# Banded linear attention plus int4 and LoRA FFN with layernorms

A Trainium2 kernel in raw Bass, and a series of changes to it. Each change is traced through the code, then its result is given.

The kernel splits each of four 1024-token sequences into two units of 512 tokens, so eight units pass through a software pipeline written separately for each engine. DVE and Pool compute the first normalisation; ACT and DVE write the normalised tiles, and PE transposes them, forms banded scores, mixes tokens and computes the attention and FFN outputs in eight PSUM banks. ACT moves PSUM results to SBUF and takes the sums of squares, DVE masks scores and applies the second normalisation, and Pool adds both branches into `res_out`, which the sync engine stores. Counting semaphores order the work: each producer adds to a count, and each consumer in the pipeline waits for a value derived from its unit or batch number. A prologue prepares combined weights, including the int4 quantisation, while the first units are already under way.

## The reference

~~~python
import numpy as np
import jax
import jax.numpy as jnp
def _softmax(x, axis=-1):
    return jax.nn.softmax(x, axis=axis)
def _gelu(x):
    return jax.nn.gelu(x, approximate=True)
def _silu(x):
    return jax.nn.silu(x)
def _sigmoid(x):
    return jax.nn.sigmoid(x)
def _layernorm(x, axis=-1, eps=1e-05):
    m = jnp.mean(x, axis=axis, keepdims=True)
    v = jnp.var(x, axis=axis, keepdims=True)
    return (x - m) / jnp.sqrt(v + eps)
def _scatter_add(tgt, idx, src, axis=0):
    return tgt.at[idx].add(src)
def _segment_sum(src, seg, n):
    return jax.ops.segment_sum(src, seg, n)
kernel_name = 'mk_prb_d1_jaxref_r8_5249ec'
def setup_inputs(seed: int=0):
    np.random.seed(seed)
    _w = jnp.asarray
    def _L0_attn_setup():
        import jax, jax.numpy as jnp
        import numpy as np
        N_EMBD = 128
        BLOCK_SIZE = 256
        ATTN_SPAN = 32
        LN_EPS = 1e-05
        def _band_mask(T, span, dtype):
            ones = jnp.ones((T, T), dtype=dtype)
            return jnp.tril(ones, 0) * (1.0 - jnp.tril(ones, -span))
        def _layer_norm(h, w, b):
            mu = jnp.mean(h, axis=-1, keepdims=True)
            var = jnp.var(h, axis=-1, keepdims=True)
            return (h - mu) * jax.lax.rsqrt(var + LN_EPS) * w + b
        key = jax.random.key(seed)
        k_x, k_w, k_b, k_lw = jax.random.split(key, 4)
        B, T, C = (4, BLOCK_SIZE, N_EMBD)
        x = jax.random.normal(k_x, (B, T, C), dtype=jnp.float32)
        lim = 1.0 / np.sqrt(C)
        W_qkv = jax.random.uniform(k_w, (C, 3 * C), minval=-lim, maxval=lim, dtype=jnp.float32)
        b_qkv = jax.random.uniform(k_b, (3 * C,), minval=-lim, maxval=lim, dtype=jnp.float32)
        ln_w = jnp.ones((C,), dtype=jnp.float32)
        ln_b = jnp.zeros((C,), dtype=jnp.float32)
        return {'x': x, 'W_qkv': W_qkv, 'b_qkv': b_qkv, 'ln_w': ln_w, 'ln_b': ln_b}
    _L0_attn_in = _L0_attn_setup()
    def _L0_ffn_setup():
        import jax, jax.numpy as jnp
        import numpy as np
        INT4_QMAX = 7.0
        def simulate_quantize_int4(w):
            scale = jnp.max(jnp.abs(w)) / INT4_QMAX
            q = jnp.clip(jnp.round(w / scale), -8.0, 7.0)
            return q * scale
        key = jax.random.key(seed)
        k_x, k_w, k_bias, k_a, k_b = jax.random.split(key, 5)
        d_in, features, rank = (128, 128, 16)
        x = jax.random.normal(k_x, (4, 1024, d_in), dtype=jnp.float32)
        kernel = jax.random.normal(k_w, (d_in, features), dtype=jnp.float32)
        bias = jax.random.normal(k_bias, (features,), dtype=jnp.float32)
        a = jax.random.normal(k_a, (d_in, rank), dtype=jnp.float32) * (1.0 / np.sqrt(d_in))
        b = jax.random.normal(k_b, (rank, features), dtype=jnp.float32) * 0.01
        return {'x': x, 'kernel': kernel, 'bias': bias, 'a': a, 'b': b}
    _L0_ffn_in = _L0_ffn_setup()
    _d = {'L0_attn_x': _L0_attn_in['x'], 'L0_attn_W_qkv': _L0_attn_in['W_qkv'], 'L0_attn_b_qkv': _L0_attn_in['b_qkv'], 'L0_attn_ln_w': _L0_attn_in['ln_w'], 'L0_attn_ln_b': _L0_attn_in['ln_b'], 'L0_ffn_kernel': _L0_ffn_in['kernel'], 'L0_ffn_bias': _L0_ffn_in['bias'], 'L0_ffn_a': _L0_ffn_in['a'], 'L0_ffn_b': _L0_ffn_in['b']}
    _x0 = _d['L0_attn_x']
    _d['L0_attn_x'] = jax.random.normal(jax.random.fold_in(jax.random.key(seed), 1), (4, 1024, 128), dtype=_x0.dtype)
    del _x0
    return _d
def reference(L0_attn_x, L0_attn_W_qkv, L0_attn_b_qkv, L0_attn_ln_w, L0_attn_ln_b, L0_ffn_kernel, L0_ffn_bias, L0_ffn_a, L0_ffn_b):
    def _L0_attn_ref(x, W_qkv, b_qkv, ln_w, ln_b):
        import jax, jax.numpy as jnp
        import numpy as np
        N_EMBD = 128
        BLOCK_SIZE = 256
        ATTN_SPAN = 32
        LN_EPS = 1e-05
        def _band_mask(T, span, dtype):
            ones = jnp.ones((T, T), dtype=dtype)
            return jnp.tril(ones, 0) * (1.0 - jnp.tril(ones, -span))
        def _layer_norm(h, w, b):
            mu = jnp.mean(h, axis=-1, keepdims=True)
            var = jnp.var(h, axis=-1, keepdims=True)
            return (h - mu) * jax.lax.rsqrt(var + LN_EPS) * w + b
        B, T, C = x.shape
        qkv = x @ W_qkv + b_qkv
        q, k, v = jnp.split(qkv, 3, axis=-1)
        scale = np.sqrt(C * ATTN_SPAN).astype(np.float32)
        scores = jnp.einsum('bid,bjd->bij', q, k) / scale
        scores = scores * _band_mask(T, ATTN_SPAN, x.dtype)[None, :, :]
        out = jnp.einsum('bij,bjd->bid', scores, v)
        return _layer_norm(out, ln_w, ln_b)
    def _L0_ffn_ref(x, kernel, bias, a, b):
        import jax, jax.numpy as jnp
        import numpy as np
        INT4_QMAX = 7.0
        def simulate_quantize_int4(w):
            scale = jnp.max(jnp.abs(w)) / INT4_QMAX
            q = jnp.clip(jnp.round(w / scale), -8.0, 7.0)
            return q * scale
        w = simulate_quantize_int4(kernel)
        y = jnp.einsum('bsd,df->bsf', x, w) + bias
        lora = jnp.einsum('bsr,rf->bsf', jnp.einsum('bsd,dr->bsr', x, a), b)
        return y + lora
    x = L0_attn_x
    xn = _layernorm(x, axis=-1)
    x = x + _L0_attn_ref(xn, L0_attn_W_qkv, L0_attn_b_qkv, L0_attn_ln_w, L0_attn_ln_b) + _L0_ffn_ref(xn, L0_ffn_kernel, L0_ffn_bias, L0_ffn_a, L0_ffn_b)
    return x
_drawn_inputs = setup_inputs
def setup_inputs(seed=0):
    import zlib
    import numpy as np
    out = dict(_drawn_inputs(seed))
    spreads = {'L0_attn_ln_w': (1.0, 0.6), 'L0_attn_ln_b': (0.0, 0.8)}
    factors = {'L0_attn_b_qkv': 4.042, 'L0_ffn_a': 8.0, 'L0_ffn_b': 8.0}
    for name, (base, spread) in spreads.items():
        noise = np.random.default_rng([zlib.crc32(name.encode()), seed]).standard_normal(out[name].shape)
        drawn = base * np.exp(spread * noise) if base else spread * noise
        out[name] = jnp.asarray(drawn.astype(out[name].dtype))
    for name, factor in factors.items():
        out[name] = (out[name] * factor).astype(out[name].dtype)
    return out
~~~

## The kernel

This version passes the check below.

~~~python
import concourse.bass as bass
from concourse import mybir
from contextlib import ExitStack
F32 = mybir.dt.float32
I32 = mybir.dt.int32
ALU = mybir.AluOpType
ACT = mybir.ActivationFunctionType
AX = mybir.AxisListType
def band_block_kernel(nc, x, w_qkv, b_qkv, ln_w, ln_b, w_ffn, bias_ffn, lora_a, lora_b, out):
    C = 128
    B, T, _ = x.shape
    TILES = 4
    UTOK = TILES * C
    HALFU = TILES // 2
    HEAD = 3
    UNITS = T // UTOK
    SPAN = 32
    REACH = C + SPAN
    HALF = C // 2
    RANK = lora_a.shape[1]
    EPS = 1e-5
    SCORE_SCALE = 1.0 / float(C * SPAN) ** 0.5
    QMAX = 7.0
    ROUND = 12582912.0
    TOP12 = -4096
    WARM = (10, 0, 0)
    assert UNITS == 2 and x.shape[2] == C
    x_v = x.rearrange("b (u k p) c -> b u p k c", u=UNITS, p=C)
    out_v = out.rearrange("b (u k p) c -> b u p k c", u=UNITS, p=C)
    with ExitStack() as ctx:
        def sb(name, shape, dt=F32):
            return ctx.enter_context(nc.sbuf_tensor(name, shape, dt))
        def pb(name, shape=(128, 512)):
            return ctx.enter_context(nc.psum_tensor(name, list(shape), F32))
        def sem(name):
            return ctx.enter_context(nc.semaphore(name))
        wqkv_sb = sb("wqkv_sb", [C, 3 * C])
        bqkv_row = sb("bqkv_row", [1, 3 * C])
        bias_rows = sb("bias_rows", [2, C])
        wf_raw = sb("wf_raw", [C, C])
        a_sb = sb("a_sb", [C, RANK])
        b_sb = sb("b_sb", [RANK, C])
        lnw_b = sb("lnw_b", [C, C])
        ident = sb("ident", [C, C])
        centre = sb("centre", [C, C])
        ones = sb("ones", [C, C])
        inv_rows = sb("inv_rows", [2, C])
        mask = sb("mask", [C, REACH])
        minus_half = sb("minus_half", [C, TILES])
        eps_col = sb("eps_col", [C, TILES])
        qkvT = sb("qkvT", [C, 3 * C])
        warm_out = sb("warm_out", [C, 1])
        g_sb = sb("g_sb", [C, C])
        wv_sb = sb("wv_sb", [C, C])
        aT_sb = sb("aT_sb", [RANK, C])
        wf_sb = sb("wf_sb", [C, C])
        small = sb("small", [C, 12])
        amax, gmax, q0, e7a, e7, scale, rscale, nrscale, sc_hi, sc_lo = (small[:, n:n + 1] for n in range(10))
        dmax = sb("dmax", [C, C])
        quo = sb("quo", [C, C])
        quo_hi = sb("quo_hi", [C, C])
        quo_lo = sb("quo_lo", [C, C])
        res = sb("res", [C, 4, C])
        quo2 = sb("quo2", [C, C])
        qint = sb("qint", [C, C])
        qclip = sb("qclip", [C, C])
        wq4 = sb("wq4", [C, C])
        x_sb = sb("x_sb", [C, B * UNITS * TILES, C])
        stats = [sb(f"stats{h}", [C, TILES, 6]) for h in range(2)]
        meanvar = [sb(f"meanvar{h}", [C, TILES, 2]) for h in range(2)]
        vareps = [sb(f"vareps{h}", [C, TILES]) for h in range(2)]
        rstd = [sb(f"rstd{h}", [C, TILES]) for h in range(2)]
        mr = [sb(f"mr{h}", [C, TILES]) for h in range(2)]
        shift = [sb(f"shift{h}", [C, TILES]) for h in range(2)]
        xt = [sb(f"xt{h}", [C, TILES, C]) for h in range(2)]
        xt_carry = sb("xt_carry", [C, C])
        xtT = [sb(f"xtT{h}", [C, UTOK]) for h in range(2)]
        zT = [sb(f"zT{h}", [C, UTOK]) for h in range(2)]
        sm = [sb(f"sm{h}", [C, TILES, REACH]) for h in range(2)]
        sxT = [sb(f"sxT{h}", [C, UTOK]) for h in range(2)]
        sq_junk = sb("sq_junk", [C, TILES, C])
        ssq = [sb(f"ssq{h}", [C, TILES]) for h in range(2)]
        vareps2 = [sb(f"vareps2{h}", [C, TILES]) for h in range(2)]
        rstd2 = [sb(f"rstd2{h}", [C, TILES]) for h in range(2)]
        att = [sb(f"att{h}", [C, TILES, C]) for h in range(2)]
        xy = [sb(f"xy{h}", [C, TILES, C]) for h in range(2)]
        res_out = [sb(f"res_out{h}", [C, TILES, C]) for h in range(2)]
        w_ps = pb("w_ps")
        xT_ps = pb("xT_ps")
        z_ps = pb("z_ps")
        s_ps = [pb(f"s_ps{n}") for n in range(2)]
        sx_ps = pb("sx_ps")
        o_ps = [pb("o_ps"), w_ps]
        y_ps = pb("y_ps")
        wqkv_in, bqkv_in, biasf_in, lnb_in, wf_in, a_in, b_in, lnw_in = (
            sem(n) for n in ("wqkv_in", "bqkv_in", "biasf_in", "lnb_in", "wf_in", "a_in", "b_in", "lnw_in"))
        x_first_in = sem("x_first_in")
        x_in = [sem(f"x_in{h}") for h in range(2)]
        stored = [sem(f"stored{h}") for h in range(2)]
        ones_set = sem("ones_set")
        ident_set = sem("ident_set")
        centre_set = sem("centre_set")
        mask_set = sem("mask_set")
        pool_chain = sem("pool_chain")
        s_ps_zeroed = sem("s_ps_zeroed")
        qkvT_done = sem("qkvT_done")
        qkvT_ready = sem("qkvT_ready")
        aT_done = sem("aT_done")
        aT_ready = sem("aT_ready")
        g_done = sem("g_done")
        g_ready = sem("g_ready")
        wv_done = sem("wv_done")
        wv_ready = sem("wv_ready")
        dmax_ready = sem("dmax_ready")
        gmax_done = sem("gmax_done")
        dve_chain = sem("dve_chain")
        wq4_ready = sem("wq4_ready")
        wf_done = sem("wf_done")
        wf_ready = sem("wf_ready")
        bn_done = sem("bn_done")
        stats_ready = sem("stats_ready")
        vareps_chain = sem("vareps_chain")
        rstd_ready = sem("rstd_ready")
        shift_chain = sem("shift_chain")
        shift_ready = sem("shift_ready")
        xt_head_ready = sem("xt_head_ready")
        xt_tail_ready = sem("xt_tail_ready")
        carry_ready = sem("carry_ready")
        xT_done = sem("xT_done")
        xtT_ready = sem("xtT_ready")
        z_done = sem("z_done")
        zT_ready = sem("zT_ready")
        s_done = sem("s_done")
        sm_ready = sem("sm_ready")
        sx_done = sem("sx_done")
        sxT_ready = sem("sxT_ready")
        o_done = sem("o_done")
        ssq_ready = sem("ssq_ready")
        rstd2_chain = sem("rstd2_chain")
        rstd2_ready = sem("rstd2_ready")
        att_ready = sem("att_ready")
        y_done = sem("y_done")
        xy_ready = sem("xy_ready")
        res_ready = [sem(f"res_ready{h}") for h in range(2)]
        def unit_of_x(i, h, k, count=1):
            first = (2 * i + h) * TILES + k
            if isinstance(first, int):
                return x_sb[:, first:first + count, :]
            return x_sb[:, bass.ds(first, count), :]
        block = ctx.enter_context(nc.Block())
        @block.sync
        def _(sp):
            for h in range(UNITS):
                sp.sem_inc(stored[h], 16)
            sp.dma_start(x_sb[:, 0:HALFU, :], x_v[0, 0, :, 0:HALFU, :]).then_inc(x_first_in, 16)
            sp.dma_start(x_sb[:, HALFU:TILES, :], x_v[0, 0, :, HALFU:TILES, :]).then_inc(x_in[0], 16)
            sp.dma_start(bqkv_row[:, :], b_qkv.rearrange("(a n) -> a n", a=1)).then_inc(bqkv_in, 16)
            sp.dma_start(x_sb[:, TILES:2 * TILES, :], x_v[0, 1]).then_inc(x_in[1], 16)
            sp.dma_start(a_sb[:, :], lora_a).then_inc(a_in, 16)
            sp.wait_ge(x_in[0], 16)
            sp.dma_start(x_sb[:, 2 * TILES:3 * TILES, :], x_v[1, 0]).then_inc(x_in[0], 16)
            sp.dma_start(b_sb[:, :], lora_b).then_inc(b_in, 16)
            sp.dma_start(bias_rows[0:1, :], bias_ffn.rearrange("(a n) -> a n", a=1)).then_inc(biasf_in, 16)
            sp.dma_start(bias_rows[1:2, :], ln_b.rearrange("(a n) -> a n", a=1)).then_inc(lnb_in, 16)
            sp.wait_ge(x_in[1], 16)
            sp.dma_start(x_sb[:, 3 * TILES:4 * TILES, :], x_v[1, 1]).then_inc(x_in[1], 16)
            sp.dma_start(lnw_b[:, :], ln_w.rearrange("(a n) -> a n", a=1).to_broadcast([C, C])).then_inc(lnw_in, 16)
            with sp.Fori(2, B) as i:
                for h in range(UNITS):
                    sp.wait_ge(x_in[h], 16 * i)
                    sp.dma_start(x_sb[:, bass.ds((2 * i + h) * TILES, TILES), :], x_v[i, h]).then_inc(x_in[h], 16)
            with sp.Fori(0, B) as i:
                for h in range(UNITS):
                    sp.wait_ge(res_ready[h], i + 1)
                    sp.dma_start(out_v[i, h], res_out[h][:, :, :]).then_inc(stored[h], 16)
            for h in range(UNITS):
                sp.wait_ge(stored[h], 16 * (B + 1))
        @block.gpsimd
        def _(pool):
            nc.gpsimd.memset(ones[:, :], 1.0).then_inc(ones_set, 1)
            nc.gpsimd.memset(centre[:, :], -1.0 / C)
            nc.gpsimd.memset(inv_rows[:, :], 1.0 / C)
            nc.gpsimd.memset(ident[:, :], 0.0)
            nc.gpsimd.memset(minus_half[:, :], -0.5)
            nc.gpsimd.memset(eps_col[:, :], EPS)
            nc.gpsimd.memset(mask[:, :], 1.0).then_inc(pool_chain, 1)
            pool.wait_ge(pool_chain, 1)
            nc.gpsimd.affine_select(out=centre[:, :], in_=centre[:, :], compare_op=ALU.not_equal,
                                    fill=1.0 - 1.0 / C, base=0, pattern=[[-1, C]],
                                    channel_multiplier=1).then_inc(centre_set, 1)
            nc.gpsimd.affine_select(out=ident[:, :], in_=ident[:, :], compare_op=ALU.not_equal, fill=1.0,
                                    base=0, pattern=[[-1, C]], channel_multiplier=1).then_inc(ident_set, 1)
            nc.gpsimd.affine_select(out=mask[:, :], in_=mask[:, :], compare_op=ALU.is_ge, fill=0.0,
                                    base=0, pattern=[[1, REACH]], channel_multiplier=-1).then_inc(pool_chain, 1)
            pool.wait_ge(pool_chain, 2)
            nc.gpsimd.affine_select(out=mask[:, :], in_=mask[:, :], compare_op=ALU.is_ge, fill=0.0,
                                    base=SPAN - 1, pattern=[[-1, REACH]],
                                    channel_multiplier=1).then_inc(mask_set, 1)
            def inverse_deviation(i, h):
                u = 2 * i + h
                pool.wait_ge(stats_ready, u + 1)
                if not isinstance(u, int) or u >= 2:
                    pool.wait_ge(xt_head_ready, u - 1)
                nc.gpsimd.tensor_tensor(vareps[h][:, :], meanvar[h][:, :, 1], eps_col[:, :],
                                        ALU.add).then_inc(vareps_chain, 1)
                pool.wait_ge(vareps_chain, u + 1)
                nc.gpsimd.tensor_tensor(rstd[h][:, :], vareps[h][:, :], minus_half[:, :],
                                        ALU.pow).then_inc(rstd_ready, 1)
            def second_norm(i, h):
                u = 2 * i + h
                pool.wait_ge(ssq_ready, u + 1)
                nc.gpsimd.tensor_tensor(vareps2[h][:, :], ssq[h][:, :], eps_col[:, :],
                                        ALU.add).then_inc(rstd2_chain, 1)
                pool.wait_ge(rstd2_chain, u + 1)
                nc.gpsimd.tensor_tensor(rstd2[h][:, :], vareps2[h][:, :], minus_half[:, :],
                                        ALU.pow).then_inc(rstd2_ready, 1)
            def finish(i, h):
                u = 2 * i + h
                pool.wait_ge(att_ready, u + 1)
                pool.wait_ge(xy_ready, u + 1)
                pool.wait_ge(stored[h], 16 * (i + 1))
                nc.gpsimd.tensor_tensor(res_out[h][:, :, :], att[h][:, :, :], xy[h][:, :, :],
                                        ALU.add).then_inc(res_ready[h], 1)
            for u in range(3):
                inverse_deviation(u // 2, u % 2)
            with pool.Fori(0, B - 2) as i:
                for h in range(UNITS):
                    inverse_deviation(*((i + 1, 1), (i + 2, 0))[h])
                    second_norm(i, h)
                    finish(i, h)
            for u in range(2 * (B - 2), 2 * B):
                if u == 2 * (B - 2):
                    inverse_deviation(B - 1, 1)
                second_norm(u // 2, u % 2)
                finish(u // 2, u % 2)
        @block.scalar
        def _(act):
            act.dma_start(wqkv_sb[:, :], w_qkv).then_inc(wqkv_in, 16)
            act.dma_start(wf_raw[:, :], w_ffn).then_inc(wf_in, 16)
            act.wait_ge(ones_set, 1)
            nc.scalar.activation(warm_out[:, :], ones[:, 0:1], ACT.Square)
            def evacuate_xT(i, h):
                act.wait_ge(xT_done, 2 * i + h + 1)
                nc.scalar.activation(xtT[h][:, :], xT_ps[:, :], ACT.Copy).then_inc(xtT_ready, 1)
            def evacuate_z(i, h):
                act.wait_ge(z_done, 2 * i + h + 1)
                nc.scalar.activation(zT[h][:, :], z_ps[:, :], ACT.Copy).then_inc(zT_ready, 1)
            def evacuate_sx(i, h):
                act.wait_ge(sx_done, 2 * i + h + 1)
                nc.scalar.activation(sxT[h][:, :], sx_ps[:, :], ACT.Copy).then_inc(sxT_ready, 1)
            def square_sums(i, h):
                act.wait_ge(o_done, 2 * i + h + 1)
                for k in range(TILES):
                    last = nc.scalar.activation(sq_junk[:, k, :], o_ps[h][:, k * C:(k + 1) * C], ACT.Square,
                                                scale=float(C) ** -0.5,
                                                accum_out=ssq[h][:, k:k + 1])
                last.then_inc(ssq_ready, 1)
            def keep_carry(i):
                act.wait_ge(xt_tail_ready, 2 * i + 1)
                if not isinstance(i, int) or i > 0:
                    act.wait_ge(sx_done, 2 * i)
                nc.scalar.activation(xt_carry[:, :], xt[0][:, TILES - 1, :], ACT.Copy).then_inc(carry_ready, 1)
            def normalise(i, h, k, head=HEAD):
                if k == 0:
                    act.wait_ge(shift_ready, 2 * i + h + 1)
                ins = nc.scalar.activation(xt[h][:, k:k + 1, :], unit_of_x(i, h, k), ACT.Identity,
                                           scale=rstd[h][:, k:k + 1], bias=shift[h][:, k:k + 1])
                if k == head - 1:
                    ins.then_inc(xt_head_ready, 1)
            act.wait_ge(qkvT_done, 1)
            nc.scalar.activation(qkvT[:, :], w_ps[:, 0:3 * C], ACT.Copy).then_inc(qkvT_ready, 1)
            for k in range(HALFU):
                normalise(0, 0, k, HALFU)
            act.wait_ge(g_done, 1)
            nc.scalar.activation(g_sb[:, :], z_ps[:, 0:C], ACT.Copy, scale=SCORE_SCALE).then_inc(g_ready, 1)
            evacuate_xT(0, 0)
            act.wait_ge(aT_done, 1)
            nc.scalar.activation(aT_sb[:, :], y_ps[0:RANK, 0:C], ACT.Copy).then_inc(aT_ready, 1)
            act.wait_ge(wv_done, 1)
            nc.scalar.activation(wv_sb[:, :], o_ps[0][:, 0:C], ACT.Copy).then_inc(wv_ready, 1)
            keep_carry(0)
            evacuate_z(0, 0)
            def step(i, h, following, second):
                if following:
                    evacuate_xT(*following)
                evacuate_sx(i, h)
                if second:
                    normalise(*second, 0)
                if following:
                    evacuate_z(*following)
                if second:
                    normalise(*second, 1)
                square_sums(i, h)
                if second:
                    normalise(*second, 2)
                if h and following:
                    keep_carry(i + 1)
            for k in range(HEAD):
                normalise(0, 1, k)
            evacuate_xT(0, 1)
            evacuate_sx(0, 0)
            normalise(1, 0, 0)
            evacuate_z(0, 1)
            normalise(1, 0, 1)
            square_sums(0, 0)
            act.wait_ge(wf_done, 1)
            nc.scalar.activation(wf_sb[:, :], w_ps[:, 0:C], ACT.Copy).then_inc(wf_ready, 1)
            normalise(1, 0, 2)
            with act.Fori(0, B - 2) as i:
                step(i, 1, (i + 1, 0), (i + 1, 1))
                step(i + 1, 0, (i + 1, 1), (i + 2, 0))
            step(B - 2, 1, (B - 1, 0), (B - 1, 1))
            step(B - 1, 0, (B - 1, 1), None)
            step(B - 1, 1, None, None)
        @block.vector
        def _(dve):
            def link(count, ins):
                ins.then_inc(dve_chain, 1)
                dve.wait_ge(dve_chain, count)
            def moments(i, h):
                dve.wait_ge(x_in[h], 16 * (i + 1))
                for k in range(TILES):
                    last = nc.vector.bn_stats(stats[h][:, k, :], unit_of_x(i, h, k))
                last.then_inc(bn_done, 1)
            def aggregate(h):
                for k in range(TILES):
                    last = nc.vector.bn_aggr(meanvar[h][:, k, :], stats[h][:, k, :])
                last.then_inc(stats_ready, 1)
            def make_shift(i, h):
                u = 2 * i + h
                dve.wait_ge(rstd_ready, u + 1)
                nc.vector.scalar_tensor_tensor(mr[h][:, :], meanvar[h][:, :, 0], -1.0, rstd[h][:, :],
                                               ALU.mult, ALU.mult).then_inc(shift_chain, 1)
                dve.wait_ge(shift_chain, u + 1)
                nc.vector.tensor_scalar(shift[h][:, :], mr[h][:, :], 1.0, None, ALU.add).then_inc(shift_ready, 1)
            def normalise(i, h, head=HEAD):
                u = 2 * i + h
                if not isinstance(u, int) or u >= 2:
                    dve.wait_ge(sx_done, u - 1)
                    if h == 0:
                        dve.wait_ge(carry_ready, i)
                dve.wait_ge(shift_ready, u + 1)
                for k in range(head, TILES):
                    last = nc.vector.tensor_scalar(xt[h][:, k:k + 1, :], unit_of_x(i, h, k), rstd[h][:, k:k + 1],
                                                   shift[h][:, k:k + 1], ALU.mult, ALU.add)
                last.then_inc(xt_tail_ready, 1)
            def mask_scores(i, h, n):
                dve.wait_ge(s_done, 2 * (2 * i + h) + n + 1)
                nc.vector.tensor_tensor(
                    sm[h][:, 2 * n:2 * n + 2, :],
                    s_ps[n][:, 0:2 * REACH].rearrange("p (k r) -> p k r", k=2),
                    mask[:, :].unsqueeze(1).to_broadcast([C, 2, REACH]), ALU.mult).then_inc(sm_ready, 1)
            def add_residual(i, h):
                dve.wait_ge(y_done, 2 * i + h + 1)
                nc.vector.tensor_tensor(xy[h][:, :, :], y_ps[:, :].rearrange("p (k c) -> p k c", k=TILES),
                                        unit_of_x(i, h, 0, TILES), ALU.add).then_inc(xy_ready, 1)
            def second_norm(i, h):
                dve.wait_ge(rstd2_ready, 2 * i + h + 1)
                for k in range(TILES):
                    last = nc.vector.scalar_tensor_tensor(att[h][:, k, :], o_ps[h][:, k * C:(k + 1) * C],
                                                          rstd2[h][:, k:k + 1], lnw_b[:, :], ALU.mult, ALU.mult)
                last.then_inc(att_ready, 1)
            nc.vector.memset(s_ps[0][:, :], 0.0)
            nc.vector.memset(s_ps[1][:, :], 0.0).then_inc(s_ps_zeroed, 1)
            dve.wait_ge(x_first_in, 16)
            for k in range(TILES):
                if k == HALFU:
                    dve.wait_ge(x_in[0], 16)
                last = nc.vector.bn_stats(stats[0][:, k, :], x_sb[:, k, :])
            last.then_inc(bn_done, 1)
            dve.wait_ge(bn_done, 1)
            aggregate(0)
            dve.wait_ge(wf_in, 16)
            link(1, nc.vector.tensor_reduce(amax, wf_raw[:, :], AX.X, ALU.max, apply_absolute_value=True))
            dve.wait_ge(ident_set, 1)
            nc.vector.tensor_scalar(dmax[:, :], ident[:, :], amax, None, ALU.mult).then_inc(dmax_ready, 1)
            moments(0, 1)
            make_shift(0, 0)
            normalise(0, 0, HALFU)
            dve.wait_ge(bn_done, 2)
            aggregate(1)
            dve.wait_ge(gmax_done, 1)
            link(2, nc.vector.tensor_reduce(gmax, sx_ps[:, 0:C], AX.X, ALU.max))
            link(3, nc.vector.tensor_scalar(q0, gmax, 1.0 / QMAX, None, ALU.mult))
            link(4, nc.vector.scalar_tensor_tensor(e7a, q0, -(QMAX + 1.0), gmax, ALU.mult, ALU.add))
            link(5, nc.vector.tensor_tensor(e7, e7a, q0, ALU.add))
            link(6, nc.vector.scalar_tensor_tensor(scale, e7, 1.0 / QMAX, q0, ALU.mult, ALU.add))
            link(7, nc.vector.reciprocal(rscale, scale))
            nc.vector.tensor_scalar(nrscale, rscale, -1.0, None, ALU.mult)
            link(8, nc.vector.tensor_scalar(sc_hi.bitcast(I32), scale.bitcast(I32), TOP12, None, ALU.bitwise_and))
            nc.vector.tensor_tensor(sc_lo, scale, sc_hi, ALU.subtract)
            link(9, nc.vector.tensor_scalar(quo[:, :], wf_raw[:, :], rscale, None, ALU.mult))
            make_shift(0, 1)
            normalise(0, 1)
            moments(1, 0)
            dve.wait_ge(bn_done, 3)
            aggregate(0)
            dve.wait_ge(mask_set, 1)
            for n in range(2):
                mask_scores(0, 0, n)
            link(10, nc.vector.tensor_scalar(quo_hi[:, :].bitcast(I32), quo[:, :].bitcast(I32), TOP12, None,
                                             ALU.bitwise_and))
            nc.vector.scalar_tensor_tensor(res[:, 0, :], quo_hi[:, :], sc_hi, wf_raw[:, :], ALU.mult, ALU.subtract)
            link(11, nc.vector.tensor_tensor(quo_lo[:, :], quo[:, :], quo_hi[:, :], ALU.subtract))
            link(12, nc.vector.scalar_tensor_tensor(res[:, 1, :], quo_hi[:, :], sc_lo, res[:, 0, :], ALU.mult, ALU.add))
            link(13, nc.vector.scalar_tensor_tensor(res[:, 2, :], quo_lo[:, :], sc_hi, res[:, 1, :], ALU.mult, ALU.add))
            link(14, nc.vector.scalar_tensor_tensor(res[:, 3, :], quo_lo[:, :], sc_lo, res[:, 2, :], ALU.mult, ALU.add))
            link(15, nc.vector.scalar_tensor_tensor(quo2[:, :], res[:, 3, :], nrscale, quo[:, :], ALU.mult, ALU.add))
            make_shift(1, 0)
            link(16, nc.vector.tensor_scalar(qint[:, :], quo2[:, :], ROUND, ROUND, ALU.add, ALU.subtract))
            link(17, nc.vector.tensor_scalar(qclip[:, :], qint[:, :], QMAX, -QMAX - 1.0, ALU.min, ALU.max))
            nc.vector.tensor_scalar(wq4[:, :], qclip[:, :], scale, None, ALU.mult).then_inc(wq4_ready, 1)
            def step(i, h, following, second, third):
                if third:
                    moments(*third)
                    dve.wait_ge(bn_done, 2 * third[0] + third[1] + 1)
                if second:
                    normalise(*second)
                if third:
                    aggregate(third[1])
                if following:
                    for n in range(2):
                        mask_scores(*following, n)
                if third:
                    make_shift(*third)
                add_residual(i, h)
                second_norm(i, h)
            dve.wait_ge(lnw_in, 16)
            with dve.Fori(0, B - 2) as i:
                step(i, 0, (i, 1), (i + 1, 0), (i + 1, 1))
                step(i, 1, (i + 1, 0), (i + 1, 1), (i + 2, 0))
            step(B - 2, 0, (B - 2, 1), (B - 1, 0), (B - 1, 1))
            step(B - 2, 1, (B - 1, 0), (B - 1, 1), None)
            step(B - 1, 0, (B - 1, 1), None, None)
            step(B - 1, 1, None, None, None)
        @block.tensor
        def _(pe):
            def used(counter, u):
                if not isinstance(u, int) or u > 0:
                    pe.wait_ge(counter, u)
            def transpose_unit(i, h):
                u = 2 * i + h
                pe.wait_ge(xt_head_ready, u + 1)
                pe.wait_ge(xt_tail_ready, u + 1)
                used(xtT_ready, u)
                for k in range(TILES):
                    last = nc.tensor.transpose(xT_ps[:, k * C:(k + 1) * C], xt[h][:, k, :], ident[:, :])
                last.then_inc(xT_done, 1)
            def project_z(i, h):
                u = 2 * i + h
                pe.wait_ge(xtT_ready, u + 1)
                used(zT_ready, u)
                nc.tensor.matmul(z_ps[:, :], g_sb[:, :], xtT[h][:, :], start=True, stop=True).then_inc(z_done, 1)
            def scores(i, h):
                u = 2 * i + h
                pe.wait_ge(zT_ready, u + 1)
                for n in range(2):
                    used(sm_ready, 2 * u - 1 + n)
                    for k in (2 * n, 2 * n + 1):
                        for a in range(2):
                            key = k * C + a * HALF
                            queries = min(HALF + SPAN, UTOK - key)
                            col = (k - 2 * n) * REACH + a * HALF
                            last = nc.tensor.matmul(s_ps[n][a * HALF:(a + 1) * HALF, col:col + queries],
                                                    xtT[h][:, key:key + HALF], zT[h][:, key:key + queries],
                                                    start=True, stop=True)
                    if n == 1 and h == 1:
                        last = nc.tensor.matmul(s_ps[1][HALF:C, REACH + C:2 * REACH], xtT[0][:, UTOK - HALF:UTOK],
                                                zT[1][:, 0:SPAN], start=True, stop=True)
                    last.then_inc(s_done, 1)
            def mix_tokens(i, h):
                u = 2 * i + h
                pe.wait_ge(sm_ready, 2 * u + 2)
                used(sxT_ready, u)
                if h:
                    pe.wait_ge(carry_ready, i + 1)
                for k in range(TILES):
                    queries = min(REACH, UTOK - k * C)
                    last = nc.tensor.matmul(sx_ps[:, k * C:k * C + queries], xt[h][:, k, :], sm[h][:, k, 0:queries],
                                            start=(k == 0), stop=(k == TILES - 1 and not h), skip_group_check=True)
                if h:
                    last = nc.tensor.matmul(sx_ps[:, 0:SPAN], xt_carry[:, :], sm[h][:, TILES - 1, C:REACH],
                                            start=False, stop=True, skip_group_check=True)
                last.then_inc(sx_done, 1)
            def attention_out(i, h):
                u = 2 * i + h
                pe.wait_ge(sxT_ready, u + 1)
                used(att_ready, u - 1)
                for k in range(TILES):
                    last = nc.tensor.matmul(o_ps[h][:, k * C:(k + 1) * C], sxT[h][:, k * C:(k + 1) * C], wv_sb[:, :],
                                            start=True, stop=True)
                last.then_inc(o_done, 1)
            def ffn(i, h):
                u = 2 * i + h
                used(xy_ready, u)
                for k in range(TILES):
                    last = nc.tensor.matmul(y_ps[:, k * C:(k + 1) * C], xtT[h][:, k * C:(k + 1) * C], wf_sb[:, :],
                                            start=True, stop=True)
                last.then_inc(y_done, 1)
            def keep_busy(count, bank):
                for _ in range(count):
                    nc.tensor.matmul(bank[:, 0:C], ones[:, :], ones[:, :], start=True, stop=True)
            pe.wait_ge(ones_set, 1)
            keep_busy(WARM[0], o_ps[0])
            pe.wait_ge(centre_set, 1)
            pe.wait_ge(wqkv_in, 16)
            pe.wait_ge(bqkv_in, 16)
            for n in range(3):
                cols = slice(n * C, (n + 1) * C)
                nc.tensor.matmul(w_ps[:, cols], wqkv_sb[:, cols], centre[:, :], start=True, stop=False)
                last = nc.tensor.matmul(w_ps[:, cols], bqkv_row[:, cols], inv_rows[0:1, :], start=False, stop=True)
            last.then_inc(qkvT_done, 1)
            pe.wait_ge(dmax_ready, 1)
            nc.tensor.matmul(sx_ps[:, 0:C], ones[:, :], dmax[:, :], start=True, stop=True).then_inc(gmax_done, 1)
            pe.wait_ge(qkvT_ready, 1)
            nc.tensor.matmul(z_ps[:, 0:C], qkvT[:, 0:C], qkvT[:, C:2 * C], start=True, stop=True).then_inc(g_done, 1)
            keep_busy(WARM[1], w_ps)
            pe.wait_ge(ident_set, 1)
            transpose_unit(0, 0)
            pe.wait_ge(a_in, 16)
            nc.tensor.matmul(y_ps[0:RANK, 0:C], a_sb[:, :], centre[:, :], start=True, stop=True).then_inc(aT_done, 1)
            nc.tensor.matmul(o_ps[0][:, 0:C], qkvT[:, 2 * C:3 * C], centre[:, :], start=True, stop=True).then_inc(wv_done, 1)
            keep_busy(WARM[2], w_ps)
            pe.wait_ge(g_ready, 1)
            project_z(0, 0)
            pe.wait_ge(s_ps_zeroed, 1)
            scores(0, 0)
            transpose_unit(0, 1)
            pe.wait_ge(gmax_done, 1)
            pe.wait_ge(dve_chain, 2)
            mix_tokens(0, 0)
            project_z(0, 1)
            pe.wait_ge(wv_ready, 1)
            attention_out(0, 0)
            scores(0, 1)
            pe.wait_ge(wq4_ready, 1)
            pe.wait_ge(aT_ready, 1)
            pe.wait_ge(b_in, 16)
            pe.wait_ge(biasf_in, 16)
            pe.wait_ge(lnb_in, 16)
            nc.tensor.matmul(w_ps[:, 0:C], centre[:, :], wq4[:, :], start=True, stop=False)
            nc.tensor.matmul(w_ps[:, 0:C], aT_sb[:, :], b_sb[:, :], start=False, stop=False)
            nc.tensor.matmul(w_ps[:, 0:C], inv_rows[:, :], bias_rows[:, :], start=False, stop=True).then_inc(wf_done, 1)
            pe.wait_ge(wf_ready, 1)
            ffn(0, 0)
            def step(i, h, following):
                if following:
                    transpose_unit(*following)
                mix_tokens(i, h)
                if following:
                    project_z(*following)
                attention_out(i, h)
                if following:
                    scores(*following)
                ffn(i, h)
            step(0, 1, (1, 0))
            with pe.Fori(0, B - 2) as i:
                step(i + 1, 0, (i + 1, 1))
                step(i + 1, 1, (i + 2, 0))
            step(B - 1, 0, (B - 1, 1))
            step(B - 1, 1, None)
_INS = ['L0_attn_x', 'L0_attn_W_qkv', 'L0_attn_b_qkv', 'L0_attn_ln_w', 'L0_attn_ln_b',
        'L0_ffn_kernel', 'L0_ffn_bias', 'L0_ffn_a', 'L0_ffn_b']
_OUTS = [((4, 1024, 128), 'float32')]
def kernel(**inputs):
    import numpy as _np
    import concourse.bacc as _bacc
    from concourse import mybir as _mybir
    from concourse.bass_utils import run_bass_kernel_spmd as _run
    nc = _bacc.Bacc("TRN2", target_bir_lowering=False, num_devices=1)
    arrays, args = {}, []
    for name in _INS:
        a = _np.ascontiguousarray(inputs[name])
        arrays[f"in_{name}_dram"] = a
        args.append(nc.dram_tensor(f"in_{name}_dram", a.shape, _mybir.dt.from_np(a.dtype), kind="ExternalInput").ap())
    for i, (shape, dtype) in enumerate(_OUTS):
        dt = _mybir.dt.from_np(_np.dtype(dtype))
        args.append(nc.dram_tensor(f"out_{i}_dram", shape, dt, kind="ExternalOutput").ap())
    band_block_kernel(nc, *args)
    r = _run(nc, [arrays], core_ids=[0])
    got = tuple(r.results[0][f"out_{i}_dram"] for i in range(len(_OUTS)))
    return got[0]
~~~

## The check

Each version is built for the chip and then run in the instruction-level simulator with its race detector on. The run must end, and the outputs must be finite and agree with the reference within bounds. A version can fail by a data race (a PSUM bank conflict among them), a semaphore race, a deadlock, NaN or inf, wrong values, a read of memory that it has not written, or a refusal by the build. The simulator fills memory that was never written with NaN and refuses most reads of bytes that still belong to an earlier tile.

## Change 1, to the kernel above

~~~diff
--- before.py
+++ after.py
@@ -23,7 +23,7 @@
     QMAX = 7.0
     ROUND = 12582912.0
     TOP12 = -4096
-    WARM = (10, 0, 0)
+    WARM = (20, 10, 3)
     assert UNITS == 2 and x.shape[2] == C
     x_v = x.rearrange("b (u k p) c -> b u p k c", u=UNITS, p=C)
     out_v = out.rearrange("b (u k p) c -> b u p k c", u=UNITS, p=C)
@@ -92,6 +92,8 @@
         sx_ps = pb("sx_ps")
         o_ps = [pb("o_ps"), w_ps]
         y_ps = pb("y_ps")
+        last_sx = (sx_ps, z_ps)
+        last_o = (w_ps, xT_ps)
         wqkv_in, bqkv_in, biasf_in, lnb_in, wf_in, a_in, b_in, lnw_in = (
             sem(n) for n in ("wqkv_in", "bqkv_in", "biasf_in", "lnb_in", "wf_in", "a_in", "b_in", "lnw_in"))
         x_first_in = sem("x_first_in")
@@ -142,6 +144,11 @@
         y_done = sem("y_done")
         xy_ready = sem("xy_ready")
         res_ready = [sem(f"res_ready{h}") for h in range(2)]
+        half_sx_done = sem("half_sx_done")
+        half_sxT_ready = sem("half_sxT_ready")
+        half_o_done = sem("half_o_done")
+        half_ssq_ready = sem("half_ssq_ready")
+        weighted = sem("weighted")
         def unit_of_x(i, h, k, count=1):
             first = (2 * i + h) * TILES + k
             if isinstance(first, int):
@@ -225,13 +232,13 @@
                 inverse_deviation(u // 2, u % 2)
             with pool.Fori(0, B - 2) as i:
                 for h in range(UNITS):
+                    second_norm(i, h)
                     inverse_deviation(*((i + 1, 1), (i + 2, 0))[h])
-                    second_norm(i, h)
                     finish(i, h)
             for u in range(2 * (B - 2), 2 * B):
+                second_norm(u // 2, u % 2)
                 if u == 2 * (B - 2):
                     inverse_deviation(B - 1, 1)
-                second_norm(u // 2, u % 2)
                 finish(u // 2, u % 2)
         @block.scalar
         def _(act):
@@ -269,16 +276,15 @@
                     ins.then_inc(xt_head_ready, 1)
             act.wait_ge(qkvT_done, 1)
             nc.scalar.activation(qkvT[:, :], w_ps[:, 0:3 * C], ACT.Copy).then_inc(qkvT_ready, 1)
+            act.wait_ge(g_done, 1)
+            nc.scalar.activation(g_sb[:, :], z_ps[:, 0:C], ACT.Copy, scale=SCORE_SCALE).then_inc(g_ready, 1)
             for k in range(HALFU):
                 normalise(0, 0, k, HALFU)
-            act.wait_ge(g_done, 1)
-            nc.scalar.activation(g_sb[:, :], z_ps[:, 0:C], ACT.Copy, scale=SCORE_SCALE).then_inc(g_ready, 1)
-            evacuate_xT(0, 0)
             act.wait_ge(aT_done, 1)
             nc.scalar.activation(aT_sb[:, :], y_ps[0:RANK, 0:C], ACT.Copy).then_inc(aT_ready, 1)
+            evacuate_xT(0, 0)
             act.wait_ge(wv_done, 1)
             nc.scalar.activation(wv_sb[:, :], o_ps[0][:, 0:C], ACT.Copy).then_inc(wv_ready, 1)
-            keep_carry(0)
             evacuate_z(0, 0)
             def step(i, h, following, second):
                 if following:
@@ -289,23 +295,23 @@
                 if following:
                     evacuate_z(*following)
                 if second:
-                    normalise(*second, 1)
-                square_sums(i, h)
-                if second:
-                    normalise(*second, 2)
+                    for k in range(1, HEAD):
+                        normalise(*second, k)
                 if h and following:
                     keep_carry(i + 1)
+                square_sums(i, h)
+            keep_carry(0)
             for k in range(HEAD):
                 normalise(0, 1, k)
             evacuate_xT(0, 1)
             evacuate_sx(0, 0)
             normalise(1, 0, 0)
             evacuate_z(0, 1)
-            normalise(1, 0, 1)
+            for k in range(1, HEAD):
+                normalise(1, 0, k)
             square_sums(0, 0)
             act.wait_ge(wf_done, 1)
             nc.scalar.activation(wf_sb[:, :], w_ps[:, 0:C], ACT.Copy).then_inc(wf_ready, 1)
-            normalise(1, 0, 2)
             with act.Fori(0, B - 2) as i:
                 step(i, 1, (i + 1, 0), (i + 1, 1))
                 step(i + 1, 0, (i + 1, 1), (i + 2, 0))
@@ -395,9 +401,6 @@
             moments(1, 0)
             dve.wait_ge(bn_done, 3)
             aggregate(0)
-            dve.wait_ge(mask_set, 1)
-            for n in range(2):
-                mask_scores(0, 0, n)
             link(10, nc.vector.tensor_scalar(quo_hi[:, :].bitcast(I32), quo[:, :].bitcast(I32), TOP12, None,
                                              ALU.bitwise_and))
             nc.vector.scalar_tensor_tensor(res[:, 0, :], quo_hi[:, :], sc_hi, wf_raw[:, :], ALU.mult, ALU.subtract)
@@ -406,6 +409,9 @@
             link(13, nc.vector.scalar_tensor_tensor(res[:, 2, :], quo_lo[:, :], sc_hi, res[:, 1, :], ALU.mult, ALU.add))
             link(14, nc.vector.scalar_tensor_tensor(res[:, 3, :], quo_lo[:, :], sc_lo, res[:, 2, :], ALU.mult, ALU.add))
             link(15, nc.vector.scalar_tensor_tensor(quo2[:, :], res[:, 3, :], nrscale, quo[:, :], ALU.mult, ALU.add))
+            dve.wait_ge(mask_set, 1)
+            for n in range(2):
+                mask_scores(0, 0, n)
             make_shift(1, 0)
             link(16, nc.vector.tensor_scalar(qint[:, :], quo2[:, :], ROUND, ROUND, ALU.add, ALU.subtract))
             link(17, nc.vector.tensor_scalar(qclip[:, :], qint[:, :], QMAX, -QMAX - 1.0, ALU.min, ALU.max))
@@ -514,12 +520,12 @@
             nc.tensor.matmul(sx_ps[:, 0:C], ones[:, :], dmax[:, :], start=True, stop=True).then_inc(gmax_done, 1)
             pe.wait_ge(qkvT_ready, 1)
             nc.tensor.matmul(z_ps[:, 0:C], qkvT[:, 0:C], qkvT[:, C:2 * C], start=True, stop=True).then_inc(g_done, 1)
+            pe.wait_ge(a_in, 16)
+            nc.tensor.matmul(y_ps[0:RANK, 0:C], a_sb[:, :], centre[:, :], start=True, stop=True).then_inc(aT_done, 1)
             keep_busy(WARM[1], w_ps)
+            nc.tensor.matmul(o_ps[0][:, 0:C], qkvT[:, 2 * C:3 * C], centre[:, :], start=True, stop=True).then_inc(wv_done, 1)
             pe.wait_ge(ident_set, 1)
             transpose_unit(0, 0)
-            pe.wait_ge(a_in, 16)
-            nc.tensor.matmul(y_ps[0:RANK, 0:C], a_sb[:, :], centre[:, :], start=True, stop=True).then_inc(aT_done, 1)
-            nc.tensor.matmul(o_ps[0][:, 0:C], qkvT[:, 2 * C:3 * C], centre[:, :], start=True, stop=True).then_inc(wv_done, 1)
             keep_busy(WARM[2], w_ps)
             pe.wait_ge(g_ready, 1)
             project_z(0, 0)
~~~

The change lengthens the warm-up, reorders the weight preparation and the ACT, DVE and PE prologue work, moves `keep_carry` ahead of `square_sums`, has Pool run `second_norm` before `inverse_deviation`, and declares unused names. Two things are to be checked: whether `ssq_ready` can be reached without the `rstd_ready` increment queued behind it, and whether `w_ps` holds nothing still needed when `keep_busy` writes it.

In Pool's loop, `second_norm` for unit u waits for `ssq_ready` at u + 1, and the `inverse_deviation` behind it raises `rstd_ready` to u + 4. On ACT, `square_sums` for u follows the `normalise` calls for unit u + 2, which need `shift_ready` at u + 3. DVE derives that from `rstd_ready` at u + 3, raised in Pool's pass for unit u - 1 or, for u = 0, by `for u in range(3)`. `keep_carry`, now in front, needs the tail of unit u + 1 and `sx_done` at u + 1. `o_done` at u + 1, for which `square_sums` waits, needs from DVE the tail of unit u + 1, the masked scores of u and `att_ready` at u - 1, all ahead of the `make_shift` that waits for the queued u + 4. Everything needed precedes the queued increment, so no circle forms.

`keep_busy(WARM[1], w_ps)` follows `pe.wait_ge(qkvT_ready, 1)`, which ACT's copy of `w_ps[:, 0:3 * C]` posts. The next reader is the `wf_sb` copy behind `wf_done`, and its first matmul restarts the same columns with `start=True`. Nothing needed is lost.

In the prologue, the `g`, `aT` and `wv` matmuls need no ACT result beyond `qkvT_ready`. DVE's links 10 to 15 use only DVE results and `wf_raw`, so `mask_scores` may follow them. The added tuples are aliases, and no instruction waits on the five added semaphores.

Verdict: it passes the check.

Result: the version passed the check.

## Change 2, on top of change 1

This one passes the check and is taken as given; later changes start from it.

~~~diff
--- before.py
+++ after.py
@@ -92,8 +92,6 @@
         sx_ps = pb("sx_ps")
         o_ps = [pb("o_ps"), w_ps]
         y_ps = pb("y_ps")
-        last_sx = (sx_ps, z_ps)
-        last_o = (w_ps, xT_ps)
         wqkv_in, bqkv_in, biasf_in, lnb_in, wf_in, a_in, b_in, lnw_in = (
             sem(n) for n in ("wqkv_in", "bqkv_in", "biasf_in", "lnb_in", "wf_in", "a_in", "b_in", "lnw_in"))
         x_first_in = sem("x_first_in")
@@ -144,11 +142,6 @@
         y_done = sem("y_done")
         xy_ready = sem("xy_ready")
         res_ready = [sem(f"res_ready{h}") for h in range(2)]
-        half_sx_done = sem("half_sx_done")
-        half_sxT_ready = sem("half_sxT_ready")
-        half_o_done = sem("half_o_done")
-        half_ssq_ready = sem("half_ssq_ready")
-        weighted = sem("weighted")
         def unit_of_x(i, h, k, count=1):
             first = (2 * i + h) * TILES + k
             if isinstance(first, int):
~~~

## Change 3, on top of change 2

~~~diff
--- before.py
+++ after.py
@@ -269,15 +269,16 @@
                     ins.then_inc(xt_head_ready, 1)
             act.wait_ge(qkvT_done, 1)
             nc.scalar.activation(qkvT[:, :], w_ps[:, 0:3 * C], ACT.Copy).then_inc(qkvT_ready, 1)
+            for k in range(HALFU):
+                normalise(0, 0, k, HALFU)
             act.wait_ge(g_done, 1)
             nc.scalar.activation(g_sb[:, :], z_ps[:, 0:C], ACT.Copy, scale=SCORE_SCALE).then_inc(g_ready, 1)
-            for k in range(HALFU):
-                normalise(0, 0, k, HALFU)
+            evacuate_xT(0, 0)
             act.wait_ge(aT_done, 1)
             nc.scalar.activation(aT_sb[:, :], y_ps[0:RANK, 0:C], ACT.Copy).then_inc(aT_ready, 1)
-            evacuate_xT(0, 0)
             act.wait_ge(wv_done, 1)
             nc.scalar.activation(wv_sb[:, :], o_ps[0][:, 0:C], ACT.Copy).then_inc(wv_ready, 1)
+            keep_carry(0)
             evacuate_z(0, 0)
             def step(i, h, following, second):
                 if following:
@@ -288,12 +289,12 @@
                 if following:
                     evacuate_z(*following)
                 if second:
-                    for k in range(1, HEAD):
-                        normalise(*second, k)
+                    normalise(*second, 1)
+                square_sums(i, h)
+                if second:
+                    normalise(*second, 2)
                 if h and following:
                     keep_carry(i + 1)
-                square_sums(i, h)
-            keep_carry(0)
             for k in range(HEAD):
                 normalise(0, 1, k)
             evacuate_xT(0, 1)
~~~

The change returns several ACT prologue instructions and the `square_sums` and `keep_carry` positions in ACT's `step` to an earlier order, leaving the PE and Pool orders alone. Two things are to be checked: whether every ACT wait in the prologue can be met under PE's present order, and whether `square_sums` ahead of `normalise(*second, 2)` leaves `ssq_ready` and `xt_head_ready` reachable for Pool.

After `pe.wait_ge(qkvT_ready, 1)`, PE issues the matmuls for `g_done`, `aT_done` and `wv_done`, then `transpose_unit(0, 0)`. The transposes need `xt_head_ready` at 1, posted by ACT's second `normalise(0, 0, k, HALFU)`, and `xt_tail_ready` at 1, posted by DVE. The `shift_ready` count behind both comes from DVE and Pool alone. Hence `evacuate_xT(0, 0)`, now ahead of the `aT_sb` and `wv_sb` copies, waits for transposes that need neither copy. PE asks for `g_ready` before `project_z(0, 0)`, `wv_ready` before `attention_out(0, 0)` and `aT_ready` before the `wf_done` group, so each source bank is rewritten only after its copy. `keep_carry(0)` needs only `xt_tail_ready` at 1. Every prologue wait can be met.

In ACT's `step` for unit u, `square_sums` needs `o_done` at u + 1. PE reaches that after transposing unit u + 1, whose `xt_head_ready` count, u + 2, ACT posted in its preceding step or the prologue. Pool's `inverse_deviation` for unit u + 3 also asks for u + 2. The later `normalise(*second, 2)` adds no wait: `shift_ready` at u + 3 was met at `k == 0`. `keep_carry`, now behind `square_sums`, posts a count that DVE's `normalise` for unit u + 3 and `mix_tokens` for unit u + 2 ask for, and `o_done` at u + 1 needs neither. Both counts remain reachable.

Verdict: it passes the check.

Result: the version passed the check.

## Change 4, on top of change 2

~~~diff
--- before.py
+++ after.py
@@ -496,11 +496,11 @@
                     last = nc.tensor.matmul(y_ps[:, k * C:(k + 1) * C], xtT[h][:, k * C:(k + 1) * C], wf_sb[:, :],
                                             start=True, stop=True)
                 last.then_inc(y_done, 1)
-            def keep_busy(count, bank):
+            def keep_busy(count):
                 for _ in range(count):
-                    nc.tensor.matmul(bank[:, 0:C], ones[:, :], ones[:, :], start=True, stop=True)
+                    nc.tensor.matmul(o_ps[0][:, C:2 * C], ones[:, :], ones[:, :], start=True, stop=True)
             pe.wait_ge(ones_set, 1)
-            keep_busy(WARM[0], o_ps[0])
+            keep_busy(WARM[0])
             pe.wait_ge(centre_set, 1)
             pe.wait_ge(wqkv_in, 16)
             pe.wait_ge(bqkv_in, 16)
@@ -515,11 +515,11 @@
             nc.tensor.matmul(z_ps[:, 0:C], qkvT[:, 0:C], qkvT[:, C:2 * C], start=True, stop=True).then_inc(g_done, 1)
             pe.wait_ge(a_in, 16)
             nc.tensor.matmul(y_ps[0:RANK, 0:C], a_sb[:, :], centre[:, :], start=True, stop=True).then_inc(aT_done, 1)
-            keep_busy(WARM[1], w_ps)
+            keep_busy(WARM[1])
             nc.tensor.matmul(o_ps[0][:, 0:C], qkvT[:, 2 * C:3 * C], centre[:, :], start=True, stop=True).then_inc(wv_done, 1)
             pe.wait_ge(ident_set, 1)
             transpose_unit(0, 0)
-            keep_busy(WARM[2], w_ps)
+            keep_busy(WARM[2])
             pe.wait_ge(g_ready, 1)
             project_z(0, 0)
             pe.wait_ge(s_ps_zeroed, 1)
~~~

The change drops `keep_busy`'s `bank` argument and sends every warm-up matmul to `o_ps[0][:, C:2 * C]`. Two things are to be checked: whether the `keep_busy(WARM[2])` writes are ordered against ACT's read of `o_ps[0][:, 0:C]` into `wv_sb` as that bank requires, and whether `attention_out` overwrites the warm-up columns before `square_sums` reads them.

PE's order here is the `wv_done` matmul into `o_ps[0][:, 0:C]`, then `transpose_unit(0, 0)`, then `keep_busy(WARM[2])`, which issues three matmuls into `o_ps[0][:, C:2 * C]`. No PE wait for `wv_ready` stands before those three; the first is ahead of `attention_out(0, 0)`. On ACT, the copy into `wv_sb` follows `evacuate_xT(0, 0)` and `act.wait_ge(wv_done, 1)`. The last PE work those waits cover is the transposes behind `xT_done`. The three warm-up matmuls come after it and carry no increment, so nothing orders them against the ACT read in either direction.

`o_ps[0]` is 512 fp32 columns, 2 KiB per partition: one bank. Both accesses span partitions 0 to 127. The Trainium skill's page "PSUM — Partial Sum Buffer" states that two engines on one bank and quadrant collide even at disjoint columns, that reads count, and that the hardware does not arbitrate. The separate columns therefore give no protection, and the read into `wv_sb` races.

The other place is sound: `attention_out` rewrites all four slices with `start=True`, and `square_sums` waits for `o_done`, so warm-up values are never consumed.

Verdict: it fails with a data race.

Result: the version failed with a data race.

~~~text
PsumBankConflict: PSUM bank conflict (core 0): Activation READ(o_ps) and the earlier PE WRITE(o_ps) both use PSUM bank 6, partitions 0-31, and nothing orders them: the earlier instruction is PE instruction #47 and engine Activation is only synchronized with PE instructions through #44. Two engines may not access one 2048-byte PSUM bank within the same 32-partition quadrant at the same time, reads included and whether or not their bytes overlap (here partitions 0-127 on PE and 0-127 on Activation): the bank is one single-ported RAM per partition and the hardware does not arbitrate. On trn2 the NEFF runs to completion and NRT reports TRAINIUM_NC_ERROR_TYPE_PSUM_COLLISION (NRT_EXEC_COMPLETED_WITH_ERR, code 1004), a colliding read can return corrupted data and a colliding Activation or DVE write is mostly dropped; measured for every pairing of a PE write, an Activation read or write and a DVE read or write in one block, clean across quadrants and across banks. Order the two with a semaphore wait, or put them on different banks. (neuron-cc's scheduler fences such pairs, in a pass concourse does not run; Tile serializes the accesses to each PSUM bank.)
[cut]
~~~
